# A change to a kernel

A Trainium2 kernel in Tile. Each change is traced through the code before it is run; then its result is given, and at the end why.

## The inputs

From the reference program:

~~~python
kernel_name = 'mk_xattn_ffn_d2_seqx_r4_0f458c'
~~~

The reference program's inputs, by name, type and shape:

~~~text
x: float32 [16, 512, 256]
ctx_1024: float32 [16, 1601, 256]
mask_BxS2_if1: int32 [16, 1601]
L0_xattn_q_w: float32 [256, 256]
L0_xattn_q_b: float32 [256]
L0_xattn_k_w: float32 [256, 256]
L0_xattn_k_b: float32 [256]
L0_xattn_v_w: float32 [256, 256]
L0_xattn_v_b: float32 [256]
L0_xattn_o_w: float32 [256, 256]
L0_xattn_o_b: float32 [256]
L0_ffn_wf: float32 [256, 256]
L0_ffn_uf: float32 [256, 256]
L0_ffn_bf: float32 [256]
L0_ffn_wi: float32 [256, 256]
L0_ffn_ui: float32 [256, 256]
L0_ffn_bi: float32 [256]
L0_ffn_wc: float32 [256, 256]
L0_ffn_uc: float32 [256, 256]
L0_ffn_bc: float32 [256]
L0_ffn_wo: float32 [256, 256]
L0_ffn_uo: float32 [256, 256]
L0_ffn_bo: float32 [256]
L0_ffn_in_c: float32 [256]
L1_xattn_W_q: float32 [256, 256]
L1_xattn_b_q: float32 [256]
L1_xattn_W_k: float32 [256, 256]
L1_xattn_b_k: float32 [256]
L1_xattn_W_v: float32 [256, 256]
L1_xattn_b_v: float32 [256]
L1_xattn_W_o: float32 [256, 256]
L1_xattn_b_o: float32 [256]
L1_ffn_Wg: float32 [8, 256]
L1_ffn_W1: float32 [8, 256, 1024]
L1_ffn_b1: float32 [8, 1024]
L1_ffn_W2: float32 [8, 1024, 256]
L1_ffn_b2: float32 [8, 256]
~~~

## The kernel

This version passes the check below. Parts that the changes do not touch are left out, as marked.

~~~python
import math
from contextlib import ExitStack
from types import SimpleNamespace
import numpy as np
import concourse.bass as bass
import concourse.tile as tile
from concourse import mybir
from concourse._compat import with_exitstack
from concourse.ap import dram_disjoint_views
F32 = mybir.dt.float32
F32R = mybir.dt.float32r
I32 = mybir.dt.int32
AF = mybir.ActivationFunctionType
ALU = mybir.AluOpType
AX = mybir.AxisListType
PSUM = bass.MemoryType.PSUM
DRAM = bass.MemoryType.DRAM
P = 128
D = 256
DS = D + 2
NOWHERE = 1 << 20
H = 16
HD = 16
NG = 4
S = 512
NQ = S // P
SK = 1601
SKP = 1604
NPT = 10
WIN = 64
BW = P + WIN
E = 8
HID = 1024
NEG = -1.0e30
EPS = 1e-5
BQ0, BK0, BV0, BQ1, BK1, BV1, BG, CIN, KROW, QROW, B1 = 0, 4, 8, 10, 12, 14, 16, 22, 24, 25, 26
NCOL = B1 + E * (HID // P)
RO0, RO1, RFO, RB2 = 0, 256, 512, 768
NROW = RB2 + E * D
C_ID, C_UT, C_IOTA = 0, 128, 256
NCST = C_IOTA + E
C_COS, C_SIN, C_BAND, C_CAP = 0, 512, 1024, 1216
NCST0 = C_CAP + BW
def _capacity(tokens):
    return int(round(2 * tokens * 1.05 / E))
@with_exitstack
def tile_kernel(ctx: ExitStack, tc: tile.TileContext, a, out):
    nc = tc.nc
    B = out.shape[0]
    T = B * S
    CAP = _capacity(T)
    NTE = -(-CAP // P)
    CAPP = NTE * P
    const = ctx.enter_context(tc.tile_pool(name="const", bufs=1))
    dram = ctx.enter_context(tc.tile_pool(name="dram", bufs=1, space=DRAM))
    cst = const.tile([P, NCST], F32)
# ... lines 57 to 60 left out
    cols = const.tile([P, NCOL], F32)
    nc.sync.dma_start(out=cols, in_=a["cols"])
    rows = const.tile([1, RB2], F32)
    nc.sync.dma_start(out=rows, in_=a["rows"][:, 0:RB2])
    ones = const.tile([P, P], F32)
    nc.vector.memset(ones, 1.0)
    mhalf = const.tile([P, NQ], F32)
    nc.vector.memset(mhalf, -0.5)
    one_row = ones[0:1, :]
    bg_half = const.tile([P, 4], F32)
    nc.vector.tensor_scalar_mul(bg_half, cols[:, BG : BG + 4], 0.5)
    cu = const.tile([P, NQ, D], F32)
    qscale = const.tile([P, B], F32)
    slots = dram.tile([E * CAPP, DS], F32)
    x1_d = [dram.tile([P, NQ, D], F32, name=f"x1_d{b}") for b in range(B)]
    xnT_d = [dram.tile([P, 2, S], F32, name=f"xnT_d{b}") for b in range(B)]
    x3_d = [dram.tile([P, NQ, D], F32, name=f"x3_d{b}") for b in range(B)]
    def layernorm_stats(pool, x_t, mo, qs):
        for q in qs:
            st = pool.tile([P, 6], F32, name="st")
            nc.vector.bn_stats(st, x_t[:, q, :])
            nc.vector.bn_aggr(mo[:, q, :], st)
    def normalize(pool, o, x_t, mo, engine=nc.gpsimd):
        nc.vector.tensor_scalar_add(mo[:, :, 1], mo[:, :, 1], EPS)
        rs = pool.tile([P, NQ], F32, name="rs")
        nc.gpsimd.tensor_tensor(rs, mo[:, :, 1], mhalf, ALU.pow)
        for q in range(NQ):
            engine.tensor_scalar(
                o[:, q, :], x_t[:, q, :], mo[:, q, 0:1], rs[:, q : q + 1], ALU.subtract, ALU.mult
            )
    def fold_bias(pool, ps, bo, b_v, w_o, b_o):
        bvb = pool.tile([P, 2, P], F32, name="bvb", bufs=1)
# ... lines 93 to 103 left out
    ks_d = [dram.tile([H // 2, P, SKP], F32, name=f"ks_d{i}") for i in range(2)]
    kd_d = [dram.tile([H // 2, P, SKP], F32, name=f"kd_d{i}") for i in range(2)]
    qs_d = [dram.tile([H // 2, P, S], F32, name=f"qs_d{i}") for i in range(2)]
    m_d = dram.tile([B, SKP], F32, name="m_d")
    kept = const.tile([P, 2, -(-SK // P), B // 2], F32)
    rcnt = const.tile([P, B], F32)
    first_weights = [const.tile([P, 2, D], F32, name=f"{n}_w") for n in ("wk1", "wfo", "wq1")]
    wk1, wfo, wq1 = first_weights
    parts = ((0, 402), (402, 402), (804, 400), (1204, 400))
    def stacked(t_d, m, r):
        return t_d[4 * m : 4 * m + 4].rearrange("p (h r d) n -> (p h) r d n", h=2, r=4)[:, r]
    def key_pieces(pool, bank, bufs, pieces=2):
        st = {}
        KN = SKP // pieces
        def split(x, name, n):
            hi = pool.tile([P, n], F32, name=f"{name}hi", bufs=bufs.get(name, 2))
            lo = pool.tile([P, n], F32, name=f"{name}lo", bufs=bufs.get(name, 2))
            nc.vector.tensor_single_scalar(
                hi.bitcast(I32), x.bitcast(I32), -4096, op=ALU.bitwise_and
            )
            nc.gpsimd.tensor_sub(lo, x, hi)
            return hi, lo
        def mask_rows(b):
            st[b, "keep"] = pool.tile([P, SKP], F32, name="keep", bufs=1)
            nc.sync.dma_start(out=st[b, "keep"], in_=m_d[b : b + 1, :].to_broadcast([P, SKP]))
        def load(b, m, i):
            c0, n = parts[i]
            ck = pool.tile([P, 2, bufs.get("ck", S)], F32, name="ck" if "ck" in bufs else "ctxT", bufs=1 if "ck" in bufs else 2)
            nc.sync.dma_start(out=ck[:, :, 0:n], in_=a["ctxT"][b, :, :, c0 : c0 + n])
            st[b, m, i] = ck
        def project(b, m, i):
            c0, n = parts[i]
            ck = st.pop((b, m, i))
            if i == 0:
                st[b, m, "k"] = pool.tile([P, P + SKP], F32, name="kc", bufs=bufs.get("kc", 2))
                nc.gpsimd.memset(st[b, m, "k"][:, 0:P], 0.0)
                st[b, m, "sum"] = pool.tile([P, 4], F32, name="ksum")
# ... lines 141 to 159 left out
        def mean(b, m):
            t = pool.tile([P, 1], F32, name="kmean")
            nc.vector.tensor_reduce(t, st.pop((b, m, "sum")), AX.X, ALU.add, negate=True)
            nc.vector.tensor_mul(t, t, rcnt[:, b : b + 1])
            st[b, m, "mean"] = t
        def part_of(h, o=0):
            return slice(o + h * KN, o + (h + 1) * KN)
        def fill(b, m, h):
            u = pool.tile([P, KN], F32, name="u", bufs=1)
            nc.gpsimd.tensor_scalar(
                u, st[b, "keep"][:, part_of(h)], 1.0, st[b, m, "mean"], ALU.subtract, ALU.mult
            )
            st[b, m, "u"] = u
        def add(b, m, h):
            k = st[b, m, "k"][:, part_of(h, P)]
            nc.vector.scalar_tensor_tensor(
                k, k, cols[:, BK1 + m : BK1 + m + 1], st.pop((b, m, "u")), ALU.add, ALU.add
            )
        def halve(b, m, h):
            st[b, m, h, "halves"] = split(st[b, m, "k"][:, part_of(h, P)], "k", KN)
        def store(b, m, h):
            hi, lo = st.pop((b, m, h, "halves"))
            for r, t in ((0, hi), (2, hi), (1, lo), (3, lo)):
                nc.sync.dma_start(out=stacked(ks_d[b % 2], m, r)[:, :, part_of(h)], in_=t)
        def differ(b, m, h):
            k = st[b, m, "k"]
            u = pool.tile([P, KN], F32, name="u", bufs=1)
            nc.gpsimd.tensor_sub(u, k[:, part_of(h, P)], k[:, part_of(h)])
            st[b, m, "u"] = u
        def halve_d(b, m, h):
            st[b, m, h, "halves"] = split(st.pop((b, m, "u")), "k", KN)
        def store_d(b, m, h):
            hi, lo = st.pop((b, m, h, "halves"))
            for r, t in ((0, hi), (2, hi), (1, lo), (3, lo)):
                nc.sync.dma_start(out=stacked(kd_d[b % 2], m, r)[:, :, part_of(h)], in_=t)
# ... lines 195 to 208 left out
    with ExitStack() as l0:
        wp = l0.enter_context(tc.tile_pool(name="w0", bufs=1))
        pool = l0.enter_context(tc.tile_pool(name="l0", bufs=2))
        psum = l0.enter_context(tc.tile_pool(name="ps0", bufs=1, space=PSUM))
        l0.enter_context(tc.manual_schedule())
        def bank():
            return psum.tile([P, S], F32, name="x", tag="x", bufs=2)
        def weight(name, shape):
            t = wp.tile(shape, F32, name=name)
            nc.sync.dma_start(out=t, in_=a[name])
            return t
        state = {}
        def load_x(b):
            x_t = pool.tile([P, NQ, D], F32, name="x_t")
            nc.sync.dma_start(out=x_t, in_=a["x"][b])
            state[b]["x"] = x_t
        def load(b):
            ctxT = pool.tile([P, 2, S], F32, name="ctxT")
            nc.sync.dma_start(out=ctxT, in_=a["ctxT"][b, :, :, 0:S])
            state[b] = {"ctx": ctxT}
            load_x(b)
# ... lines 230 to 238 left out
        bq_s = wp.tile([P, 4], F32)
        nc.vector.tensor_scalar_mul(bq_s, cols[:, BQ0 : BQ0 + 4], HD**-0.5)
        zero = pool.tile([P, S], F32, name="rot")
        nc.gpsimd.memset(zero, 0.0)
        fill = pool.tile([P, S], F32, name="r")
        nc.vector.tensor_copy(fill, cols[:, QROW : QROW + 1].to_broadcast([P, S]))
        k_d = [dram.tile([NG, P, S], F32, name=f"k_d{i}") for i in range(2)]
        q_d = [dram.tile([NG, P, S], F32, name=f"q_d{i}") for i in range(2)]
        raw_d = [dram.tile([NG, P, S], F32, name=f"raw_d{i}") for i in range(2)]
        rec_d = [dram.tile([H, S], F32, name=f"rec0_d{i}") for i in range(2)]
        nm_d = [dram.tile([HD, P], F32, name=f"nm0_d{i}") for i in range(NG)]
# ... lines 250 to 254 left out
        def load_first_weights():
            for w, name in zip(first_weights, ("wk1", "wfo", "wq1")):
                nc.sync.dma_start(out=w, in_=a[name])
        gates = weight("gates", [P, 6, 2, D])
        uo = weight("uo", [P, 2, D])
        b_out = wp.tile([P, D], F32)
# ... lines 261 to 263 left out
        bo = wp.tile([P, D], F32)
        flat = slots.rearrange("(p r) d -> p (r d)", p=P)
        empty = wp.tile([P, 2, DS], F32)
        nc.gpsimd.memset(empty, 0.0)
        nc.gpsimd.memset(empty[:, :, D + 1 : DS].bitcast(I32), NOWHERE)
        def clear(c):
            nc.sync.dma_start(
                out=flat[:, 2 * c * DS : 2 * (c + 1) * DS],
                in_=empty.rearrange("p r d -> p (r d)"),
            )
        NCH = -(-SK // P)
        n4 = 4 * B
        mask = {}
        def load_masks():
            n = n4
            mask_i = wp.tile([n, SKP // 4], I32)
# ... lines 280 to 282 left out
            by_chunk = wp.tile([nb * NCH, 2, P], I32)
# ... lines 284 to 295 left out
        def count_masks():
            n, mask_i = n4, mask["i"]
            keep = wp.tile([n, SKP // 4], F32)
# ... lines 299 to 301 left out
            count = wp.tile([n, 1], F32)
            nc.vector.tensor_reduce(count, keep, AX.X, ALU.add)
            own = wp.tile([n, B], F32)
# ... lines 305 to 307 left out
            dg = wp.tile([n, B], F32)
            nc.vector.tensor_scalar_mul(dg, own, count)
            mask["dg"] = dg
        def apply_masks():
# ... lines 312 to 318 left out
            none = wp.tile([P, B], F32)
            nc.vector.tensor_scalar(none, qscale, -(HD**0.5), 1.0, ALU.mult, ALU.add)
            kc = wp.tile([nb * NCH, 2, P], F32)
# ... lines 322 to 333 left out
        vts = [[wp.tile([P, 2, H, 32], F32, name=f"v0_{i}{c}") for c in range(2)] for i in range(2)]
# ... lines 335 to 338 left out
        def at(when, fn, *args):
            jobs.append((when, len(jobs), fn, args))
        def stats(b, p):
            if p == 0:
                state[b]["mo"] = pool.tile([P, NQ, 2], F32, name="mo")
            layernorm_stats(pool, state[b]["x"], state[b]["mo"], (2 * p, 2 * p + 1))
        def norm(b, engine=nc.gpsimd):
            x_n = pool.tile([P, NQ, D], F32, name="x_n", bufs=2)
            normalize(pool, x_n, state[b]["x"], state[b].pop("mo"), engine)
            state[b]["x_n"] = x_n
        def add_bias(b):
            x_t = state[b]["x"]
            nc.gpsimd.tensor_add(x_t, x_t, bo[:, None, :].to_broadcast([P, NQ, D]))
        def turn(key, b, k):
            if k == 0:
                state[b][key] = pool.tile([P, 2, S], F32, name=key, bufs=1)
            tp = bank()
            for q in range(NQ):
                nc.tensor.transpose(
                    tp[:, q * P : (q + 1) * P], state[b]["x_n"][:, q, k * P : (k + 1) * P], ident
                )
            nc.scalar.copy(state[b][key][:, k, :], tp)
        def project(b, what, m):
# ... lines 362 to 375 left out
            r = pool.tile([P, S], F32, name="r")
            nc.scalar.activation(r, ps, AF.Identity, bias=bias, scale=mult)
            rot = pool.tile([P, S], F32, name="rot")
# ... lines 379 to 387 left out
        def rope(b, what, m):
            r, rot = state[b].pop(("r", what, m))
            engine = nc.gpsimd if b else nc.vector
            engine.tensor_mul(r, r, cos)
            engine.tensor_mul(rot, rot, sin)
            engine.tensor_add(r, r, rot)
            t_d = (k_d if what == "k" else q_d)[b % 2]
            rows_d = t_d[2 * m : 2 * m + 2].rearrange("g (j s) n -> (g j) s n", s=32)
            for i in range(2):
                nc.sync.dma_start(
                    out=rows_d[:, 8 * i : 8 * i + 8, :], in_=r[64 * i : 64 * i + 64, :]
                )
        def slot(b, g):
            for what, t_d in (("k", k_d), ("q", q_d)):
                t = pool.tile([P, S], F32, name=f"{what}T", bufs=4)
                nc.sync.dma_start(out=t, in_=t_d[b % 2][g])
                state[b][what, g] = t
# ... lines 405 to 421 left out
        def head_tile():
            return psum.tile([P, 2, 256], F32, name="s", tag="s", bufs=5)
        def maxima(b, g, half):
            qT, kT = state[b]["q", g], state[b]["k", g]
            if half == 0:
                state[b]["nm", g] = pool.tile([P, HD], F32, name="nm")
            nm = state[b]["nm", g]
            sc = [head_tile() for j in range(4)]
            for i in range(2):
                q = 2 * half + i
                lo = WIN if q == 0 else 0
                for j in range(4):
                    r0 = 32 * j
# ... lines 435 to 441 left out
            for i in range(2):
                q = 2 * half + i
                lo = WIN if q == 0 else 0
                for j in range(4):
                    tmp = pool.tile([P, BW], F32, name="tmp")
# ... lines 447 to 456 left out
        def shift(b, g):
            ps = bank()
            nc.tensor.matmul(
                ps[0:HD, 0:P], lhsT=state[b].pop(("nm", g)), rhs=ident, start=True, stop=True
            )
            nmT = pool.tile([HD, P], F32, name="nmT")
            nc.scalar.mul(nmT, ps[0:HD, 0:P], -1.0)
            nc.sync.dma_start(out=nm_d[g], in_=nmT)
            nc.sync.dma_start(
                out=state[b]["q", g][HD:P:32, :],
                in_=nm_d[g].rearrange("(j q) p -> j (q p)", j=4),
            )
        def width_of(c):
            return BW if c < NQ - 1 else P
        def scores(b, g, half):
            qT, kT = state[b]["q", g], state[b]["k", g]
# ... lines 473 to 486 left out
            for j in range(4):
                pt = pool.tile([P, 2, BW], F32, name="pt", bufs=10)
                for i, w in ((slice(0, 2), BW),) if half == 0 else ((0, BW), (1, P)):
                    t, c = pt[:, i, 0:w], cap[:, 0:w]
                    if half == 0:
# ... lines 492 to 495 left out
        def values(b, g, half):
            if half == 0:
                state[b]["pv"] = psum.tile([P, S], F32, name="pv", tag="pv", bufs=1)
# ... lines 499 to 512 left out
            if half:
                raw = pool.tile([P, S], F32, name="raw")
                nc.scalar.copy(raw, pv)
                nc.sync.dma_start(out=raw_d[b % 2][g], in_=raw)
        RS = H * S // P
        def recip_a(b):
            den = pool.tile([P, RS], F32, name="den", bufs=1)
            rows_d = raw_d[b % 2].rearrange("g (j s) n -> (g j) s n", s=32)
            nc.sync.dma_start(
                out=den, in_=rows_d[:, HD, :].rearrange("h (r s) -> h r s", s=RS)
            )
            comp = pool.tile([P, 2, S], F32, name="comp", bufs=1)
            for m in range(2):
                nc.sync.dma_start(out=comp[:, m, :], in_=rows_d[8 * m : 8 * m + 8, 0:HD, :])
            state[b]["den"], state[b]["comp"] = den, comp
        def recip_b(b):
# ... lines 529 to 533 left out
            rb = pool.tile([P, 2, S], F32, name="rb", bufs=1)
# ... lines 535 to 539 left out
            state[b]["rb"] = rb
        def divide(b):
            comp, rb = state[b]["comp"], state[b]["rb"]
            for m in range(2):
                nc.gpsimd.tensor_mul(comp[:, m, :], comp[:, m, :], rb[:, m, :])
        def out_proj(b, p):
# ... lines 546 to 557 left out
            po = pool.tile([P, 2 * D], F32, name="po")
# ... lines 559 to 561 left out
        def finish(b):
            nc.sync.dma_start(out=x1_d[b], in_=state[b]["x"])
            norm(b)
        def keep_xT(b):
            nc.sync.dma_start(out=xnT_d[b], in_=state[b]["x1T"])
        def gate(b, n, m):
            o = state[b].setdefault(
                ("o", n), pool.tile([P, 2, S], F32, name=f"gate{n}", bufs=1) if m == 0 else None
# ... lines 570 to 582 left out
            if n < 2:
                bias = bg_half[:, 2 * n + m : 2 * n + m + 1]
            else:
                bias = cols[:, BG + 4 + m : BG + 5 + m]
            nc.scalar.activation(o[:, m, :], ps, AF.Tanh, bias=bias, scale=0.5 if n < 2 else 1.0)
        def step(b, p):
            f, i_, g_ = (state[b]["o", n] for n in range(3))
            c = state["c"]
            if p == 0:
                nc.vector.scalar_tensor_tensor(f, f, 1.0, c, ALU.add, ALU.mult)
                return
            nc.vector.scalar_tensor_tensor(i_, i_, 1.0, g_, ALU.add, ALU.mult)
            nc.gpsimd.tensor_add(f, f, i_)
            c2 = pool.tile([P, 2, S], F32, name="c_t")
            nc.gpsimd.tensor_scalar_mul(c2, f, 0.5)
            state["c"] = c2
            del state[b]
        c_t = pool.tile([P, 2, S], F32, name="c_t")
# ... lines 601 to 606 left out
        for b in range(B):
            s0 = b * T0
            if b:
                at(s0 - 55 if b > 1 else -50, load, b)
            for m in range(2):
                at(s0 - 43 + 2 * m, project, b, "k", m)
                at(s0 - 41 + 3 * m, rope, b, "k", m)
                at(s0 - 39.5 + m, turn, "xT", b, m)
                at(s0 - 35 + 2 * m, project, b, "q", m)
                at(s0 - 33 + 2 * m, rope, b, "q", m)
                at(s0 - 19 + 2 * m, project_v, b, m)
            for p in range(2):
                at(s0 - 51 + 2 * p, stats, b, p)
            at(s0 - 48, norm, b, nc.gpsimd if b else nc.vector)
            for g in range(NG):
                at(s0 - 20 + 8 * g, slot, b, g)
# ... lines 623 to 626 left out
                at(s0 - 8 + 8 * g, shift, b, g)
            s1 = s0 + T0
            last = b == B - 1
            at(s1 + 3, recip_a, b)
            at(s1 + 6, recip_b, b)
            at(s1 + 9.2, load_x, b)
            o = s1 + (10 if last else 13.5)
            at(o, divide, b)
            at(o + 1, add_bias, b)
            for p in range(2):
                at(o + 3.5 + 2 * p, out_proj, b, p)
                at(o + 5.5 + 2 * p, stats, b, p)
            at(o + 8.5, finish, b)
            for k in range(2):
                at(o + 13.5 + k, turn, "x1T", b, k)
            at(o + 16, keep_xT, b)
            o = s1 + (26 if last else 33)
            for n in range(3):
                for m in range(2):
                    at(o + 4 * n + 2 * m, gate, b, n, m)
            for i in range(2):
                at(o + 11 + 2 * i, step, b, i)
# ... lines 649 to 695 left out
    with ExitStack() as l1:
        wp = l1.enter_context(tc.tile_pool(name="w1", bufs=1))
        psum = l1.enter_context(tc.tile_pool(name="ps1", bufs=1, space=PSUM))
        l1.enter_context(tc.manual_schedule())
        def bank():
            return psum.tile([P, S], F32, name="m", tag="m", bufs=3)
        def weight1(name, shape):
            t = wp.tile(shape, F32, name=name)
            nc.sync.dma_start(out=t, in_=a[name])
            return t
# ... lines 706 to 708 left out
        bo = wp.tile([P, D], F32)
        hp = l1.enter_context(tc.tile_pool(name="held", bufs=1))
        pool = l1.enter_context(tc.tile_pool(name="l1", bufs=2))
        VW = HD + 1
        vts = [hp.tile([P, 2, H * VW + 16], F32, name=f"vt{i}") for i in range(7)]
        for t in vts:
            nc.gpsimd.memset(t, 0.0)
        NCH = -(-SK // P)
        PER = NG * NCH
        LEAD = 18
        negmax = hp.tile([P, NQ, P], F32)
        nc.vector.memset(negmax, 0.0)
        shift = hp.tile([P, S], F32)
        tokens = hp.tile([P, B, NQ], I32)
        nc.gpsimd.iota(tokens, pattern=[[S, B], [1, NQ]], base=0, channel_multiplier=NQ)
        seen = hp.tile([P, 2, E], F32)
        nc.vector.memset(seen, 0.0)
        jobs = []
        def at(when, fn, *args):
            jobs.append((when, len(jobs), fn, args))
        def kn_of(c):
            return min(P, SK - c * P)
        state = {b: {} for b in range(B)}
        def load_x(b):
            x_t = pool.tile([P, NQ, D], F32, name="x_t", bufs=1)
            nc.sync.dma_start(out=x_t, in_=x1_d[b])
            xnT = pool.tile([P, 2, S], F32, name="xnT", bufs=1)
            nc.sync.dma_start(out=xnT, in_=xnT_d[b])
            state[b].update(x=x_t, xnT=xnT)
        def hidden(b, p):
# ... lines 739 to 750 left out
            hs = pool.tile([P, 2 * D], F32, name="hs")
# ... lines 752 to 756 left out
        def stats(b, p):
            if p == 0:
                state[b]["mo"] = pool.tile([P, NQ, 2], F32, name="mo")
            layernorm_stats(pool, state[b]["x"], state[b]["mo"], (2 * p, 2 * p + 1))
        def norm(b, x_n):
            normalize(pool, x_n, state[b]["x"], state[b].pop("mo"))
            state[b]["x_n"] = x_n
        def norm2(b):
            x_t = state[b]["x"]
            norm(b, pool.tile([P, NQ, D], F32, name="x_n", bufs=1))
            nc.gpsimd.tensor_add(x_t, x_t, bo[:, None, :].to_broadcast([P, NQ, D]))
        def store_x3(b):
            nc.sync.dma_start(out=x3_d[b], in_=state[b]["x"])
        def turn(key, b, k):
            if k == 0:
                state[b][key] = pool.tile([P, 2, S], F32, name="xT", bufs=1)
            tp = bank()
            for q in range(NQ):
                nc.tensor.transpose(
                    tp[:, q * P : (q + 1) * P], state[b]["x_n"][:, q, k * P : (k + 1) * P], ident
                )
            nc.scalar.copy(state[b][key][:, k, :], tp)
        def project_q(b, m):
# ... lines 780 to 789 left out
            qc = pool.tile([P, S], F32, name="qc", bufs=1)
# ... lines 791 to 794 left out
        def store_q(b, m):
            hi, lo = state[b].pop(("qc", m))
            for r, t in ((0, hi), (1, hi), (2, lo), (3, lo)):
                nc.sync.dma_start(out=stacked(qs_d[b % 2], m, r), in_=t)
        keys = key_pieces(pool, bank, {})
        def load_v(b, p):
            c0 = 2 * p * P
            n = min(2 * P, SKP - c0)
            cv = pool.tile([P, 2, 2 * P], F32, name="cv", bufs=2)
            nc.sync.dma_start(out=cv[:, :, 0:n], in_=a["ctxT"][b, :, :, c0 : c0 + n])
            state[b]["cv", p] = cv
# ... lines 806 to 833 left out
        def load_ks(b, p):
            kst[b, p] = pool.tile([P, SKP], F32R, name="ks", bufs=3)
            nc.sync.dma_start(out=kst[b, p].bitcast(F32), in_=ks_d[b % 2][p])
        def load_qs(b, g):
            qst[b, g] = pool.tile([P, 2, S], F32R, name="qs", bufs=3)
            nc.sync.dma_start(
                out=qst[b, g].bitcast(F32),
                in_=qs_d[b % 2][2 * g : 2 * g + 2].rearrange("h p n -> p h n"),
            )
        def max_pair(b, i):
# ... lines 844 to 846 left out
            if i % 32 == 0:
                pms[b, g] = pool.tile([P, NQ, 4, 4], F32, name="pm")
# ... lines 849 to 864 left out
        def shift_a(b, g):
            nc.vector.tensor_reduce(
                negmax[:, :, 0:P:32], pms.pop((b, g)), AX.X, ALU.max, negate=True
            )
        def shift_b(b, g):
            ps = bank()
            for q in range(NQ):
                nc.tensor.matmul(
                    ps[:, q * P : (q + 1) * P],
                    lhsT=negmax[:, q, :],
                    rhs=ident,
                    start=True,
                    stop=True,
                )
            nc.scalar.copy(shift, ps)
        kds = {}
        runs = ((0, 3), (3, 6), (6, 9), (9, 11), (11, NCH))
        def load_kd(b, g, i):
            c0, c1 = runs[i]
            n = min(c1 * P, SKP) - c0 * P
            t = pool.tile([P, 2, 3 * P], F32R, name="kd", bufs=4)
            nc.sync.dma_start(
                out=t.bitcast(F32)[:, :, 0:n],
                in_=kd_d[b % 2][2 * g : 2 * g + 2, :, c0 * P : c0 * P + n].rearrange(
                    "h p n -> p h n"
                ),
            )
            for c in range(c0, c1):
                kds[b, g, c] = t, (c - c0) * P
        RS = H * S // P
        def gather(b, g, pv):
            raw = pool.tile([P, S], F32, name="raw", bufs=1)
            nc.scalar.copy(raw, pv)
            nc.scalar.dma_start(out=raw_d[b % 2][g], in_=raw)
        def recip_a(b):
            den = pool.tile([P, RS], F32, name="den", bufs=1)
            rows_d = raw_d[b % 2].rearrange("g (j s) n -> (g j) s n", s=32)
            nc.sync.dma_start(out=den, in_=rows_d[:, HD, :].rearrange("h (r s) -> h r s", s=RS))
            comp = pool.tile([P, 2, S], F32, name="comp", bufs=1)
            for m in range(2):
                nc.sync.dma_start(out=comp[:, m, :], in_=rows_d[8 * m : 8 * m + 8, 0:HD, :])
            state[b]["den"], state[b]["comp"] = den, comp
            x_t = pool.tile([P, NQ, D], F32, name="x3_t", bufs=1)
            nc.sync.dma_start(out=x_t, in_=x3_d[b])
            state[b]["x"] = x_t
        def recip_b(b):
            den = state[b].pop("den")
            nc.vector.reciprocal(den, den)
            nc.sync.dma_start(out=rec_d[b % 2].rearrange("h (r s) -> h r s", s=RS), in_=den)
        def recip_c(b):
            rb = pool.tile([P, 2, S], F32, name="rb", bufs=1)
            for m in range(2):
                nc.sync.dma_start(
                    out=rb[:, m, :],
                    in_=rec_d[b % 2][8 * m : 8 * m + 8, None, :].to_broadcast([8, HD, S]),
                )
            state[b]["rb"] = rb
        def divide(b, m):
            comp, rb = state[b]["comp"], state[b]["rb"]
            nc.gpsimd.tensor_mul(comp[:, m, :], comp[:, m, :], rb[:, m, :])
        def out_proj(b, p):
            comp, x_t = state[b]["comp"], state[b]["x"]
            ps = bank()
            for i in range(2):
                q = 2 * p + i
                for m in range(2):
                    nc.tensor.matmul(
                        ps[:, i * D : (i + 1) * D],
                        lhsT=comp[:, m, q * P : (q + 1) * P],
                        rhs=wo1[:, m, :],
                        start=(m == 0),
                        stop=(m == 1),
                    )
            x_p = x_t[:, 2 * p : 2 * p + 2, :].rearrange("p q d -> p (q d)")
            nc.vector.tensor_add(x_p, x_p, ps)
        def norm3(b):
            nc.sync.dma_start(out=out[b], in_=state[b]["x"])
            row = pool.tile([P, NQ, DS], F32, name="row", bufs=2)
            norm(b, row[:, :, 0:D])
            nc.gpsimd.tensor_copy(row[:, :, D + 1 : DS].bitcast(I32), tokens[:, b, :, None])
            state[b]["row"] = row
        def gate(b):
            x3T = state[b]["x3T"]
            ps = bank()
            for q in range(NQ):
                for k in range(2):
                    nc.tensor.matmul(
                        ps[:, q * E : (q + 1) * E],
                        lhsT=x3T[:, k, q * P : (q + 1) * P],
                        rhs=wg[:, k, :],
                        start=(k == 0),
                        stop=(k == 1),
                    )
            lg = pool.tile([P, NQ, E], F32, name="lg", bufs=1)
            nc.vector.tensor_copy(lg.rearrange("p q e -> p (q e)"), ps[:, 0 : NQ * E])
            red = pool.tile([P, NQ], F32, name="red", bufs=1)
            nc.vector.tensor_reduce(red, lg, AX.X, ALU.max)
            nc.vector.tensor_sub(lg, lg, wide(red))
            nc.scalar.activation(lg, lg, AF.Exp)
            state[b]["prob"], state[b]["red"] = lg, red
        def wide(t):
            return t[:, :, None].to_broadcast([P, NQ, E])
        io = iota_e[:, None, :].to_broadcast([P, NQ, E])
        def choose(b, ch):
            prob = state[b]["prob"]
            if ch == 0:
                red = state[b].pop("red")
                nc.vector.tensor_reduce(red, prob, AX.X, ALU.add)
                nc.vector.reciprocal(red, red)
                nc.vector.tensor_mul(prob, prob, wide(red))
                state[b]["top"] = pool.tile([P, 2, NQ], F32, name="top", bufs=2)
                state[b]["first"] = pool.tile([P, 2, NQ], F32, name="first", bufs=1)
                state[b]["hot"] = pool.tile([P, 2, NQ, E], F32, name="hot", bufs=1)
            tmp = pool.tile([P, NQ, E], F32, name="tmp", bufs=1)
            top, first, hot = (state[b][k][:, ch] for k in ("top", "first", "hot"))
            nc.vector.tensor_reduce(top, prob, AX.X, ALU.max)
            nc.vector.tensor_tensor(tmp, prob, wide(top), ALU.is_equal)
            nc.vector.tensor_mul(tmp, tmp, io)
            nc.vector.tensor_reduce(first, tmp, AX.X, ALU.min)
            nc.vector.tensor_tensor(hot, wide(first), io, ALU.is_equal)
            if ch == 0:
                nc.vector.scalar_tensor_tensor(prob, hot, -2.0, prob, ALU.mult, ALU.add)
        def count(b):
            hot = state[b]["hot"]
            ps = bank()
            n = 2 * NQ * E
            before = ps[:, 0:n].rearrange("p (c q e) -> p c q e", c=2, q=NQ)
            hot_f = hot.rearrange("p c q e -> p (c q e)")
            nc.tensor.matmul(ps[:, 0:n], lhsT=upper, rhs=hot_f, start=True, stop=False)
            for q in range(NQ - 1):
                nc.tensor.matmul(
                    before[:, :, q + 1 :, :],
                    lhsT=ones,
                    rhs=hot[:, :, q : q + 1, :].to_broadcast([P, 2, NQ - 1 - q, E]),
                    start=False,
                    stop=False,
                )
            nc.tensor.matmul(ps[:, n : 2 * n], lhsT=ones, rhs=hot_f, start=False, stop=True)
            counts = pool.tile([P, 2 * n], F32, name="counts", bufs=1)
            nc.vector.tensor_copy(counts, ps[:, 0 : 2 * n])
            state[b]["counts"] = counts
        def rank(b):
            ps, hot = state[b].pop("counts"), state[b].pop("hot")
            n = 2 * NQ * E
            before = ps[:, 0:n].rearrange("p (c q e) -> p c q e", c=2, q=NQ)
            now = pool.tile([P, 2, E], F32, name="now", bufs=1)
            nc.vector.tensor_reduce(
                now, ps[:, n : 2 * n].rearrange("p (c q e) -> p c e q", c=2, q=NQ), AX.X, ALU.add
            )
            nc.vector.tensor_add(now, now, seen)
            t4 = pool.tile([P, 2, NQ, E], F32, name="t4", bufs=1)
            pos = pool.tile([P, 2, NQ], F32, name="pos", bufs=1)
            nc.vector.tensor_add(t4, before, seen[:, :, None, :].to_broadcast([P, 2, NQ, E]))
            nc.vector.tensor_mul(t4, t4, hot)
            nc.vector.tensor_reduce(pos, t4, AX.X, ALU.add)
            t3 = pool.tile([P, NQ, E], F32, name="tmp", bufs=1)
            nc.vector.tensor_mul(t3, hot[:, 1], now[:, 0, None, :].to_broadcast([P, NQ, E]))
            nc.vector.tensor_copy(seen, now)
            state[b].update(pos=pos, beside=t3)
        def place(b):
            pos, first = state[b].pop("pos"), state[b].pop("first")
            room = pool.tile([P, 2, NQ], F32, name="room", bufs=1)
            nc.vector.tensor_copy(room[:, 0, :], pos[:, 0, :])
            nc.vector.tensor_reduce(room[:, 1, :], state[b].pop("beside"), AX.X, ALU.add)
            nc.vector.tensor_add(room[:, 1, :], room[:, 1, :], pos[:, 1, :])
            nc.vector.tensor_single_scalar(room, room, float(CAP), op=ALU.is_lt)
            nc.vector.tensor_scalar(
                pos[:, 1, :], pos[:, 1, :], -1.0, float(CAP - 1), ALU.mult, ALU.add
            )
            nc.vector.tensor_scalar(
                first, first, float(CAPP), float(E * CAPP - NOWHERE), ALU.mult, ALU.add
            )
            nc.vector.tensor_add(pos, pos, first)
            nc.vector.tensor_mul(pos, pos, room)
            put = pool.tile([P, 2, NQ], I32, name="put", bufs=2)
            nc.vector.tensor_single_scalar(put, pos, float(NOWHERE), op=ALU.add)
            state[b]["put"] = put
        def weigh(b, ch):
            row, top = state[b]["row"], state[b]["top"]
            nc.gpsimd.tensor_copy(row[:, :, D : D + 1], top[:, ch, :, None])
        views = dram_disjoint_views(slots, 2 * NQ)
        def dispatch(b, ch, q):
            i = ch * NQ + q
            nc.gpsimd.indirect_dma_start(
                out=slots[:, :] if i == 0 else views[i][:, :],
                out_offset=bass.IndirectOffsetOnAxis(ap=state[b]["put"][:, ch, q : q + 1], axis=0),
                in_=state[b]["row"][:, q, :],
                in_offset=None,
                bounds_check=E * CAPP - 1,
                oob_is_err=False,
            )
        probs, banks = {}, {}
        pvs = {}
        def score(b, g, c, jp):
            kn = kn_of(c)
            if c == 0 and jp == 0:
                banks[b, g] = [psum.tile([P, S], F32, name="e", tag="e", bufs=4) for j in range(4)]
                for j, sc in enumerate(banks[b, g]):
                    r0 = 32 * j
                    nc.tensor.matmul(
                        sc,
                        lhsT=ones[r0 : r0 + 32, :],
                        rhs=shift[r0 : r0 + 32, :],
                        start=True,
                        stop=True,
                    )
            kd, o = kds[b, g, c]
            scs = banks[b, g][2 * jp : 2 * jp + 2]
            for jj, sc in enumerate(scs):
                r0 = 64 * jj
                nc.tensor.matmul(
                    sc[0:kn, :],
                    lhsT=kd[r0 : r0 + 64, jp, o : o + kn],
                    rhs=qst[b, g][r0 : r0 + 64, jp, :],
                    start=False,
                    stop=True,
                    skip_group_check=True,
                )
            for jj, sc in enumerate(scs):
                pt = pool.tile([P, S], F32, name="pt", bufs=NPT)
                nc.scalar.activation(pt[0:kn, :], sc[0:kn, :], AF.Exp)
                probs[b, g, c, 2 * jp + jj] = pt
        def value(n, part):
            b, r = divmod(n, PER)
            g, c = divmod(r, NCH)
            kn = kn_of(c)
            first, last = c == 0 and part.start == 0, c == NCH - 1 and part.stop == S
            if first:
                pvs[b, g] = psum.tile([P, S], F32, name="pv", tag="pv", bufs=1)
            pv = pvs[b, g]
            for j in range(4):
                v0 = (4 * g + j) * VW
                nc.tensor.matmul(
                    pv[32 * j : 32 * j + 32, part],
                    lhsT=vts[c // 2][0:kn, c % 2, v0 : v0 + 32],
                    rhs=probs[b, g, c, j][0:kn, part],
                    start=first,
                    stop=last,
                )
            if last:
                gather(b, g, pvs.pop((b, g)))
        for b in range(B):
            s0 = b * PER
            if b:
                at(s0 - 81, keys.mask_rows, b)
            for m, os, o, od in (
                (
                    0,
                    (-75, -73, -71, -68),
                    (-67, -67, -64, -62, -60, -63, -60, -58, -56),
                    (-59, -56, -54, -55, -52, -50),
                ),
                (
                    1,
                    (-51, -45, -38, -36),
                    (-35, -35, -34, -32, -30, -34, -32, -31, -29),
                    (-25, -22, -20, -21, -18, -16),
                ),
            ):
                if b == 0:
                    continue
                for i in range(4):
                    at(s0 + os[i] - 5, keys.load, b, m, i)
                    at(s0 + os[i], keys.project, b, m, i)
                at(s0 + o[0], keys.mean, b, m)
                for h in range(2):
                    at(s0 + o[1 + 4 * h], keys.fill, b, m, h)
                    at(s0 + o[2 + 4 * h], keys.add, b, m, h)
                    at(s0 + o[3 + 4 * h], keys.halve, b, m, h)
                    at(s0 + o[4 + 4 * h], keys.store, b, m, h)
                    at(s0 + od[3 * h], keys.differ, b, m, h)
                    at(s0 + od[1 + 3 * h], keys.halve_d, b, m, h)
                    at(s0 + od[2 + 3 * h], keys.store_d, b, m, h)
            at(s0 - 71, load_x, b)
            for p, o in enumerate((-64, -62)):
                at(s0 + o, hidden, b, p)
            for p, o in enumerate((-57, -55)):
                at(s0 + o, stats, b, p)
            at(s0 - 55, norm2, b)
            at(s0 - 50, store_x3, b)
            for k, o in enumerate((-29, -27)):
                at(s0 + o, turn, "x2T", b, k)
            for m, o in enumerate((-25, -14)):
                at(s0 + o, project_q, b, m)
                at(s0 + o + 1, store_q, b, m)
            for p, o in enumerate((-8, -5, -3, -1, 3, 5, 8)):
                at(s0 + o - 5, load_v, b, p)
                at(s0 + o, project_v, b, p)
            for g in range(NG):
                first = s0 - LEAD + g * NCH
                at(first - 3, load_qs, b, g)
                at(first - 5, load_ks, b, 2 * g)
                at(first, load_ks, b, 2 * g + 1)
                last = first + NCH - 1
                at(last, shift_a, b, g)
                at(last + 1, shift_b, b, g)
                for i, (c, _) in enumerate(runs):
                    at(s0 + g * NCH + c - 6, load_kd, b, g, i)
            s1 = s0 + PER
            d = 2 if b < B - 1 else 0
            at(s1 + 2 + d, recip_a, b)
            at(s1 + 5 + d, recip_b, b)
            at(s1 + 6 + 1.5 * d, recip_c, b)
            for m in range(2):
                at(s1 + 8 + 1.5 * d, divide, b, m)
            for p, o in enumerate((10, 12)):
                at(s1 + o + 1.5 * d, out_proj, b, p)
            for p, o in enumerate((12, 14)):
                at(s1 + o + 1.5 * d, stats, b, p)
            at(s1 + 14 + 1.5 * d, norm3, b)
            for k, o in enumerate((18, 20)):
                at(s1 + o + 1.5 * d, turn, "x3T", b, k)
            at(s1 + 21 + 1.5 * d, gate, b)
            at(s1 + 23 + 1.5 * d, choose, b, 0)
            at(s1 + 25 + 1.5 * d, choose, b, 1)
            at(s1 + 34, count, b)
            at(s1 + 34, rank, b)
            at(s1 + 36, place, b)
            for ch in range(2):
                at(s1 + 36 + 9 * ch, weigh, b, ch)
                for q in range(NQ):
                    at(s1 + 37 + 9 * ch + 2 * q, dispatch, b, ch, q)
        at(-61.5, lambda: fold_bias(pool, bank(), bo, BV1, wo1, RO1))
        jobs.sort(key=lambda x: (x[0], x[1]))
        todo = iter(jobs)
        job = next(todo)
        for n in range(-84, B * PER + 60):
            bm, r = divmod(n + LEAD, PER)
            pairs = []
            if 0 <= bm < B and n + LEAD >= 0:
                g, s = divmod(r, NCH)
                i0 = 32 * g + 2 * s + s // 2
                pairs = list(range(i0, i0 + 2 + s % 2))
            live = 0 <= n < B * PER
            if live:
                b, r = divmod(n, PER)
                g, c = divmod(r, NCH)
                score(b, g, c, 0)
            three = len(pairs) == 3
            halves = [slice(0, S // 2), slice(S // 2, S)] if three else [slice(0, S)]
            if pairs:
                max_pair(bm, pairs[0])
            for i, part in enumerate(halves):
                if 1 <= n <= B * PER:
                    value(n - 1, part)
                if live and i == 0:
                    score(b, g, c, 1)
                if pairs:
                    max_pair(bm, pairs[i + 1])
            while job is not None and job[0] < n + 1:
                job[2](*job[3])
                job = next(todo, None)
        assert job is None
    with ExitStack() as l2:
        pool = l2.enter_context(tc.tile_pool(name="moe", bufs=2))
        psum = l2.enter_context(tc.tile_pool(name="ps2", bufs=2, space=PSUM))
        l2.enter_context(tc.manual_schedule())
        NH = HID // P
        rows_o = out.rearrange("b p q d -> (b p q) d")
        olds = [pool.tile([P, 4, D], F32, name=f"old{i}", bufs=1) for i in range(2)]
        for t in olds:
            nc.vector.memset(t, 0.0)
        blocks = [
            (e, t0, t1)
            for e in range(E)
            for t0, t1 in ((0, 4), (4, 8), (8, 11), (11, 14), (14, NTE))
        ]
        weights, inputs = {}, {}
        def fetch(e):
            w1 = pool.tile([P, 2, HID], F32, name="w1")
            nc.sync.dma_start(out=w1, in_=a["w1"][e])
            w2 = pool.tile([P, NH, D], F32, name="w2")
            nc.sync.dma_start(out=w2, in_=a["w2"][e])
            b2 = pool.tile([P, D], F32, name="b2")
            nc.sync.dma_start(
                out=b2,
                in_=a["rows"][:, RB2 + e * D : RB2 + (e + 1) * D].to_broadcast([P, D]),
            )
            weights[e] = w1, w2, b2
        def load(i):
            e, t0, t1 = blocks[i]
            r0 = e * CAPP + t0 * P
            xe = pool.tile([P, 4, DS], F32, name="xe", bufs=3)
            nc.sync.dma_start(
                out=xe[:, 0 : t1 - t0, :],
                in_=slots[r0 : r0 + (t1 - t0) * P, :].rearrange("(t p) d -> p t d", p=P),
            )
            inputs[i] = xe
        def turn(i):
            e, t0, t1 = blocks[i]
            xeT = pool.tile([P, 2, 512], F32, name="xeT")
            n = (t1 - t0) * P
            for k in range(2):
                tp = psum.tile([P, 512], F32, name="tp", tag="tp")
                for t in range(t1 - t0):
                    nc.tensor.transpose(
                        tp[:, t * P : (t + 1) * P], inputs[i][:, t, k * P : (k + 1) * P], ident
                    )
                nc.vector.tensor_copy(xeT[:, k, 0:n], tp[:, 0:n])
            return xeT
        def token_of(i, t):
            return bass.IndirectOffsetOnAxis(
                ap=inputs[i][:, t, D + 1 : DS].bitcast(I32), axis=0
            )
        def hidden(i, xeT):
            e, t0, t1 = blocks[i]
            n = (t1 - t0) * P
            hT = pool.tile([P, NH, 512], F32, name="hT")
            for m in range(NH):
                ps = psum.tile([P, 512], F32, name="h", tag="h", bufs=3)
                for k in range(2):
                    nc.tensor.matmul(
                        ps[:, 0:n],
                        lhsT=weights[e][0][:, k, m * P : (m + 1) * P],
                        rhs=xeT[:, k, 0:n],
                        start=(k == 0),
                        stop=(k == 1),
                    )
                at = B1 + e * NH + m
                nc.scalar.activation(
                    hT[:, m, 0:n], ps[:, 0:n], AF.Gelu, bias=cols[:, at : at + 1]
                )
            for t in range(t1 - t0):
                nc.gpsimd.indirect_dma_start(
                    out=olds[i % 2][:, t, :],
                    out_offset=None,
                    in_=rows_o,
                    in_offset=token_of(i, t),
                    bounds_check=T - 1,
                    oob_is_err=False,
                )
            return hT
        def output(i, hT):
            e, t0, t1 = blocks[i]
            for t in range(t1 - t0):
                ps = psum.tile([P, 512], F32, name="y", tag="y", bufs=3)
                for m in range(NH):
                    nc.tensor.matmul(
                        ps[:, 0:D],
                        lhsT=hT[:, m, t * P : (t + 1) * P],
                        rhs=weights[e][1][:, m, :],
                        start=(m == 0),
                        stop=(m == NH - 1),
                    )
                y_t = pool.tile([P, D], F32, name="y_t", bufs=4)
                nc.vector.tensor_add(y_t, ps[:, 0:D], weights[e][2])
                nc.vector.scalar_tensor_tensor(
                    y_t, y_t, inputs[i][:, t, D : D + 1], olds[i % 2][:, t, :], ALU.mult, ALU.add
                )
                nc.gpsimd.indirect_dma_start(
                    out=rows_o,
                    out_offset=token_of(i, t),
                    in_=y_t,
                    in_offset=None,
                    bounds_check=T - 1,
                    oob_is_err=False,
                )
        fetch(0)
        for i in range(2):
            load(i)
        xeT = turn(0)
        for i, (e, t0, t1) in enumerate(blocks):
            hT = hidden(i, xeT)
            if t0 == 0 and e + 1 < E:
                fetch(e + 1)
            if i + 2 < len(blocks):
                load(i + 2)
            if i + 1 < len(blocks):
                xeT = turn(i + 1)
            output(i, hT)
def _kparts(w):
    return np.ascontiguousarray(w.reshape(-1, P, w.shape[-1]).transpose(1, 0, 2))
def _columns(v):
    return v.reshape(-1, P).T
def _halves(v):
    return v.reshape(2, 8, 2, 8, *v.shape[1:]).swapaxes(1, 2).reshape(v.shape)
def _both(v):
    return np.concatenate([_columns(_halves(v)), _columns(_halves(v).reshape(4, -1)[[1, 0, 3, 2]])], 1)
def _constants():
    f = np.float32
    c = np.zeros((P, NCST), f)
    i = np.arange(P)
    c[:, C_ID : C_ID + P] = np.eye(P, dtype=f)
    c[:, C_UT : C_UT + P] = (i[:, None] < i[None, :]).astype(f)
    c[:, C_IOTA : C_IOTA + E] = np.arange(E, dtype=f) - 8
    c0 = np.zeros((P, NCST0), f)
    freqs = f(1.0) / f(10000.0) ** (np.arange(8, dtype=f) / f(8))
    ang = np.arange(S, dtype=f)[None, :] * freqs[:, None]
    c0[:, C_COS : C_COS + S] = np.tile(np.cos(ang), (P // 8, 1))
    c0[:, C_SIN : C_SIN + S] = np.tile(np.sin(ang), (P // 8, 1))
    c0[0:64, C_SIN : C_SIN + S] *= -1
    j = np.arange(BW)[None, :]
    seen = (j >= i[:, None]) & (j <= i[:, None] + WIN)
    c0[:, C_BAND : C_BAND + BW] = np.where(seen, f(0), f(NEG))
    c0[:, C_CAP : C_CAP + BW] = np.where(seen, f(-NEG), f(NEG))
    return c, c0
def _layout(i):
    g = {k: np.asarray(v) for k, v in i.items()}
    f = np.float32
    B = g["x"].shape[0]
    ctxT = np.zeros((B, P, 2, SKP), f)
    ctxT[..., :SK] = g["ctx_1024"].reshape(B, SK, 2, P).transpose(0, 3, 2, 1)
    mask = np.zeros((B, SKP), np.int32)
    mask[:, :SK] = g["mask_BxS2_if1"]
    x0, f0, x1 = "L0_xattn_", "L0_ffn_", "L1_xattn_"
    cols = np.concatenate(
        [
            _both(g[x0 + "q_b"]),
            _both(g[x0 + "k_b"]),
            _columns(g[x0 + "v_b"]),
            _columns(g[x1 + "b_q"]),
            _columns(g[x1 + "b_k"]),
            _columns(g[x1 + "b_v"]),
            _columns(g[f0 + "bf"]),
            _columns(g[f0 + "bi"]),
            _columns(g[f0 + "bc"]),
            _columns(g[f0 + "in_c"]),
            _columns(np.tile(np.eye(32, dtype=f)[HD + 1], 4)),
            _columns(np.tile(np.eye(32, dtype=f)[HD], 4)),
# ... lines 1384 to 1417 left out
def kernel(**inputs):
# ... lines 1419 to 1421 left out
    B = arrays["x"].shape[0]
    nc = bacc.Bacc("TRN2", target_bir_lowering=False, num_devices=1)
    aps = {
        k: nc.dram_tensor(f"in_{k}", v.shape, mybir.dt.from_np(v.dtype), kind="ExternalInput").ap()
        for k, v in arrays.items()
    }
    out = nc.dram_tensor("out", (B, P, NQ, D), F32, kind="ExternalOutput").ap()
# ... lines 1429 to 1434 left out
~~~

## The check

Each version is built for the chip and then run in the instruction-level simulator with its race detector on. The run must end, and the outputs must be finite and agree with the reference within bounds. A version can fail by a data race, a semaphore race, a deadlock, NaN or inf, wrong values, a read of memory that it has not written, or a refusal by the build. The simulator fills memory that was never written with NaN and refuses most reads of bytes that still belong to an earlier tile. Tile gives a tile its slot at its first write; tiles of one tag take their slots in the order in which the code first writes them, while other ready work may be reordered; a deadlock over slots is found when the kernel is built.

## Change 1, to the kernel above

~~~diff
--- before.py
+++ after.py
@@ -1152,31 +1152,30 @@
                 at(s0 + o, project_v, b, p)
             for g in range(NG):
                 first = s0 - LEAD + g * NCH
-                at(first - 3, load_qs, b, g)
-                at(first - 5, load_ks, b, 2 * g)
-                at(first, load_ks, b, 2 * g + 1)
+                at(first - 8, load_qs, b, g)
+                at(first - 6, load_ks, b, 2 * g)
+                at(first - 2, load_ks, b, 2 * g + 1)
                 last = first + NCH - 1
                 at(last, shift_a, b, g)
                 at(last + 1, shift_b, b, g)
                 for i, (c, _) in enumerate(runs):
                     at(s0 + g * NCH + c - 6, load_kd, b, g, i)
             s1 = s0 + PER
-            d = 2 if b < B - 1 else 0
-            at(s1 + 2 + d, recip_a, b)
-            at(s1 + 5 + d, recip_b, b)
-            at(s1 + 6 + 1.5 * d, recip_c, b)
+            at(s1 + 2, recip_a, b)
+            at(s1 + 5, recip_b, b)
+            at(s1 + 6, recip_c, b)
             for m in range(2):
-                at(s1 + 8 + 1.5 * d, divide, b, m)
+                at(s1 + 8, divide, b, m)
             for p, o in enumerate((10, 12)):
-                at(s1 + o + 1.5 * d, out_proj, b, p)
+                at(s1 + o, out_proj, b, p)
             for p, o in enumerate((12, 14)):
-                at(s1 + o + 1.5 * d, stats, b, p)
-            at(s1 + 14 + 1.5 * d, norm3, b)
+                at(s1 + o, stats, b, p)
+            at(s1 + 14, norm3, b)
             for k, o in enumerate((18, 20)):
-                at(s1 + o + 1.5 * d, turn, "x3T", b, k)
-            at(s1 + 21 + 1.5 * d, gate, b)
-            at(s1 + 23 + 1.5 * d, choose, b, 0)
-            at(s1 + 25 + 1.5 * d, choose, b, 1)
+                at(s1 + o, turn, "x3T", b, k)
+            at(s1 + 21, gate, b)
+            at(s1 + 23, choose, b, 0)
+            at(s1 + 25, choose, b, 1)
             at(s1 + 34, count, b)
             at(s1 + 34, rank, b)
             at(s1 + 36, place, b)
~~~

### Trace

1. The diff, in order.
   - `load_qs`: `first - 3` becomes `first - 8`. Tag "qs" (bufs=3, [P,2,S] F32R), reading `qs_d[b % 2][2g:2g+2]`.
   - `load_ks` for pair 2g: `first - 5` becomes `first - 6`. Tag "ks" (bufs=3), reading `ks_d[b % 2][2g]`.
   - `load_ks` for pair 2g+1: `first` becomes `first - 2`. Same tag.
   - `d` is removed. `recip_a/b/c`, `divide`, `out_proj`, `stats`, `norm3`, `turn` "x3T", `gate` and `choose` move to the times the last batch had. They come 2 or 3 steps earlier for every other batch. Tags den, comp, x3_t, rb, mo, row, xT, lg, red, top, first, hot and tmp are touched, plus DRAM `raw_d`, `rec_d`, `x3_d` and `out`.
   - No shape, index or buffer count changes.

2. The job clock. The loop is `for n in range(-84, B * PER + 60)`. A job runs at the end of iteration n when `job[0] < n + 1`, sorted by time and then by insertion. PER = 4 * 13 = 52, LEAD = 18, and `first = s0 - 18 + 13g`. The block is under `tc.manual_schedule()`, and the Python order in which jobs run is the order in which the instructions are traced. A read depends only on writes traced before it.

3. Slots of "ks". Do the earlier loads take a slot too soon? The loads go 2g at first-6 and 2g+1 at first-2. Pair 2g+1 reuses the slot of pair 2g-2, since three buffers rotate. The body of `max_pair` is partly left out, so which half reads which pair is not printed. With 32 calls per group, i = 16 is reached at s = 6 (`i0 = 32g + 12 + 3`, pairs 15 to 17 limited to 15, 16). If the first 16 calls use the even pair, it ends at prevfirst+6, and the reuse at prevfirst+11 follows. Pair 2g reuses 2g-3, from group g-2, which ended at prevfirst-1. Nothing in the printed lines makes this a cycle.

4. Data of "ks". For b > 0, `store` for m=0 runs at s0-60 and s0-56, and for m=1 at s0-30 and s0-29. The earliest new `load_ks(b, 0)` is at s0-24. Pair 4 (m=1) is read at s0-18+26-6 = s0+2. All stores come earlier. Batch 0 skips these jobs through `if b == 0: continue`, so its keys belong to the layer-0 block, some of whose lines are left out; that block comes before any layer-1 job.

5. Slots of "qs". Group g reuses the slot of group g-3. The last reader of g-3 is `score(b, g-3, 12, 1)`, at n = s0 + 13(g-3) + 12 = s0+13g-27. The new load is at s0-18+13g-8 = s0+13g-26, one iteration later. The slot's last reader is already traced, so no wait on a later instruction arises. This closes, by one step.

6. Data of "qs": who writes `qs_d` before the load? The writers are
   `for m, o in enumerate((-25, -14)): at(s0 + o, project_q, b, m); at(s0 + o + 1, store_q, b, m)`.
   So `store_q(b, 0)` is at s0-24 and `store_q(b, 1)` at s0-13. `stacked(qs_d[...], m, r)` takes `t_d[4m : 4m+4]`, so m=0 covers rows 0..3 (groups 0 and 1) and m=1 covers rows 4..7 (groups 2 and 3).
   Old and new load times by group:
   - g=0: first = s0-18; old s0-21, new s0-26. It needs m=0, stored at s0-24.
   - g=1: first = s0-5; new s0-13. It needs m=0, at s0-24, which is earlier.
   - g=2: first = s0+8; new s0. It needs m=1, at s0-13, which is earlier.
   - g=3: new s0+13, also later than its store.
   Only g=0 is inverted: the load at s0-26 precedes both `project_q` at s0-25 and the store at s0-24. The old time came three steps after the store.

7. Trip b=0. At n=-26 `load_qs(0, 0)` issues `nc.sync.dma_start(out=qst..., in_=qs_d[0][0:2]...)`. `qs_d[0]` is a DRAM tile made by `dram.tile([H // 2, P, S], ...)`. Does anything write it earlier? Its only printed writer is `store_q`, a layer-1 function, whose first run is at n=-24. `project_q` needs `x2T`, which `turn` creates at -29 and -27 from the layer-1 normalised x, so no earlier pass can hold these values. `load_first_weights` only fills wk1, wfo and wq1 in SBUF. The read therefore meets DRAM bytes that nothing has written, with no earlier write to depend on. The later store is ordered after the read as an overwrite and cannot help it.

8. Consequence. `qst[0, 0]` is the moving operand in `score(0, 0, c, jp)`. Never-written memory holds NaN in the simulator, so if the read itself were let through, the NaN would pass through `Exp` and on to `out`. The faulty read comes first. For b=1 the same happens to `qs_d[1]`. For b=2 the load picks up batch 0's queries from `qs_d[0]`: finite and stale.

9. The `d` removal, `raw_d`. The last `value` of batch b runs in iteration s1 (`value(n - 1, ...)`) and calls `gather`, which writes `raw_d[b % 2][3]`. `recip_a` now runs in iteration s1+2 instead of s1+4, still after it, so the tracked dependency exists. The Trainium skill's page on DMA says queue placement orders nothing and a completion wait is needed; Tile makes that wait from the traced write to the read of the same tile.

10. The `d` removal, chain. recip_a s1+2, recip_b s1+5, recip_c s1+6, divide s1+8, out_proj s1+10 and 12, stats s1+12 and 14, norm3 s1+14, turn s1+18 and 20, gate s1+21, choose s1+23 and 25, then count and rank at s1+34. `stats(b, 1)` and `norm3` tie at s1+14, and insertion order puts stats first. `out_proj(b, 1)` at s1+12 precedes `stats(b, 1)` at s1+14. Producers stay ahead of consumers throughout.

11. Shared single-buffer tags. "xT": `gate(b)` finishes with x3T at s1+21. Batch b+2 has s0 = s1+52, so its x2T starts at s1+23. Batch b+1's x2T was last read by `project_q` at s1-14, before s1+18. "mo": batch b+2's stats are at s1-5 and s1-3 and its norm2 is at s1-3, clear of s1+12. "tmp" is reused by rank only at s1+34. "row" has bufs=2, and b-1's last dispatch is at its own s1+52, which is this batch's s1, before norm3 at s1+14. These close.

12. Weighing. The slot rotations and the earlier epilogue hold on the printed lines. The `load_qs` move to `first - 8` does not: for group 0 of each batch the read is traced two steps before the store that feeds it, certain on every schedule. It is first met for batch 0 as a read of a DRAM tile never written. NaN in the scores would be the next symptom, and stale values for later batches come behind that. The forecast is a failure by a read of unwritten memory.

Verdict before the run: it reads memory that it has not written, or goes out of bounds (chance of passing: 3 in 100).

### Result

The version produced NaN or inf.

~~~text
NonfiniteError: qs_d0_127 has 131072 nan elements, 100%
~~~

## Trying a fix

Steps 6 and 7 found it. The message's qs_d0 is `qs_d[0]`; its 131072 elements are the 2 * 128 * 512 of `load_qs(0, 0)`, all NaN. The repair must trace group 0's load after `store_q(b, 0)`; groups 1 to 3 keep `first - 8`.

~~~diff
--- before.py
+++ after.py
@@ -1153,5 +1153,5 @@
             for g in range(NG):
                 first = s0 - LEAD + g * NCH
-                at(first - 8, load_qs, b, g)
+                at(max(first - 8, s0 - 23), load_qs, b, g)
                 at(first - 6, load_ks, b, 2 * g)
                 at(first - 2, load_ks, b, 2 * g + 1)
~~~

Group 0 now loads at s0-23, one step after `store_q(b, 0)` at s0-24, so Tile orders the read after the writes. Groups 1 to 3 load at s0-13, s0 and s0+13, each after its store. The order of the "qs" tiles and their three buffers stay as they were. The remaining risk is a second fault behind the NaN, in the earlier "ks" loads or epilogue; the build already accepted their slots, so a pass is likely. Chance of passing: 90 in 100.

The patched version passed the check.

The run confirms the order: group 0's load at s0-23 stands behind `store_q(b, 0)` at s0-24, and no second fault shows behind the first; it was not run on a chip. The patch cures the fault, because the read now depends on the write. It gives up three of the five steps of group 0's earlier start, and keeps the rest of the change. By insertion order, s0-24 would do as well.

## Why change 1 failed

Two rules decide the case: by the code, jobs are traced in time order, ties in insertion order; and Tile makes a read depend only on writes traced before it. Before the change, `first - 3` protected group 0 by tracing its load three steps after the store. A chip would be harmed too: it would load whatever DRAM held, and batch 2, if present, would load batch 0's queries (not run).

The trace in hindsight. The forecast named the right cause, but its class was a read of unwritten memory, while the check reported the same read as NaN or inf. Steps 6 and 7 decided it, and they hold. The NaN was found at the load's source, before it passed through `Exp`. One detail of step 11 is false: it lists "mo" among single-buffer tags, but that tile is made without `bufs` from a pool with `bufs=2`; its closing still holds. Step 3 rested on `max_pair`, partly left out, for which half reads which pair; step 4 left batch 0's keys to left-out lines. The patched version keeps the earlier `load_ks` times and the removal of `d`, which supports the closings in steps 3, 4 and 9 to 11 for the simulator's check.

To carry over. When a prefetch in a timed job list is moved earlier, compare its new time with the job that stores its DRAM source for every group, the first above all: here one store feeds groups 0 and 1, and only group 0 was overtaken.
